# A change to a kernel

A Trainium2 kernel in raw Bass. Each change is traced through the code before it is run; then its result is given, and at the end why.

## The inputs

From the reference program:

~~~python
kernel_name = 'mk_gnn_resnorm_d2_gnn_r32_673f43'
_drawn_inputs = setup_inputs
def setup_inputs(seed: int=0):
    np.random.seed(seed)
    _w = jnp.asarray
    def _rec_inputs():
        import jax
        import jax.numpy as jnp
        _gk = jax.random.key(seed)
        x = 0.5001 + 0.2887 * jax.random.normal(jax.random.fold_in(_gk, 1), (3125, 128), jnp.float32)
        _s = jax.random.randint(jax.random.fold_in(_gk, 2), (50000,), 0, 3125, jnp.int32)
        _d = jax.random.randint(jax.random.fold_in(_gk, 3), (50000,), 0, 3125, jnp.int32)
        _loop = jnp.arange(3125, dtype=jnp.int32)
        src = jnp.concatenate([_s, _d, _loop])
        dst = jnp.concatenate([_d, _s, _loop])
        _o = jnp.argsort(dst, stable=True)
        src = src[_o]
        dst = dst[_o]
        edge_type_9 = jax.random.randint(jax.random.fold_in(_gk, 12), (103125,), 0, 9, jnp.int32)
        return (x, src, dst, edge_type_9)
    x, src, dst, edge_type_9 = _rec_inputs()
    def _L0_gnn_setup():
        import jax, jax.numpy as jnp
        import numpy as np
        N_NODES = 50000
        HIDDEN = 128
        N_REL = 9
        N_LAYERS = 3
        N_EDGES = 18750
        key = jax.random.key(seed)
        k1, k2, k3, k4, k5 = jax.random.split(key, 5)
        edge_index = jax.random.randint(k1, (2, N_EDGES), 0, N_NODES, dtype=jnp.int64 if jax.config.jax_enable_x64 else jnp.int32)
        edge_type = jax.random.randint(k2, (N_EDGES,), 0, N_REL, dtype=edge_index.dtype)
        embeddings = jax.random.uniform(k3, (N_NODES, HIDDEN), dtype=jnp.float32)
        weights = jax.random.uniform(k4, (N_LAYERS, N_REL, HIDDEN, HIDDEN), dtype=jnp.float32)
        biases = jax.random.uniform(k5, (N_LAYERS, N_REL, HIDDEN), dtype=jnp.float32)
        return {'edge_index': edge_index, 'edge_type': edge_type, 'embeddings': embeddings, 'weights': weights, 'biases': biases}
    _L0_gnn_all = _L0_gnn_setup()
    _L0_gnn_in = {k: v for k, v in _L0_gnn_all.items() if k in ('weights', 'biases')}
    del _L0_gnn_all
    def _L1_gnn_setup():
        import jax, jax.numpy as jnp
        import numpy as np
        N_NODES = 1250
        N_EDGES = 20000
        D_FEAT = 128
        key = jax.random.key(seed)
        k1, k2, k3, k4 = jax.random.split(key, 4)
        x = jax.random.normal(k1, (N_NODES, D_FEAT), dtype=jnp.float32)
        beta = jax.random.uniform(k2, (1,), dtype=jnp.float32)
        row = jax.random.randint(k3, (N_EDGES,), 0, N_NODES)
        col = (row + 1 + jax.random.randint(k4, (N_EDGES,), 0, N_NODES - 1)) % N_NODES
        edge_index = jnp.stack([row, col]).astype(jnp.int64)
        return {'x': x, 'beta': beta, 'edge_index': edge_index}
    _L1_gnn_all = _L1_gnn_setup()
    _L1_gnn_in = {k: v for k, v in _L1_gnn_all.items() if k in ('beta',)}
    del _L1_gnn_all
    return {'x': x, 'src': src, 'dst': dst, 'edge_type_9': edge_type_9, 'L0_gnn_weights': _L0_gnn_in['weights'], 'L0_gnn_biases': _L0_gnn_in['biases'], 'L1_gnn_beta': _L1_gnn_in['beta']}
def setup_inputs(seed=0):
    import zlib
    import numpy as np
    out = dict(_drawn_inputs(seed))
    spreads = {}
    factors = {}
    for name, (base, spread) in spreads.items():
        noise = np.random.default_rng([zlib.crc32(name.encode()), seed]).standard_normal(out[name].shape)
        drawn = base * np.exp(spread * noise) if base else spread * noise
        out[name] = jnp.asarray(drawn.astype(out[name].dtype))
    for name, factor in factors.items():
        out[name] = (out[name] * factor).astype(out[name].dtype)
    return out
~~~

## The kernel

This version passes the check below. Parts that the changes do not touch are left out, as marked.

~~~python
from contextlib import ExitStack
import concourse.bass as bass
from concourse import mybir
F32 = mybir.dt.float32
BF16 = mybir.dt.bfloat16
I32 = mybir.dt.int32
I16 = mybir.dt.int16
ALU = mybir.AluOpType
ACT = mybir.ActivationFunctionType
AX = mybir.AxisListType
P = 128
U = 8
HALF = 4
G = 2
RING = 24
BIG = 1.0e30
EPS = 1e-05
NO_ROW = 999
def gnn_program(nc, x, src, dst, edge_type, weights, biases, beta, out):
    N, D = x.shape
    E = src.shape[0]
    L, R = weights.shape[0], weights.shape[1]
    NB = -(-N // P)
    NP = NB * P
    LAST = N - (NB - 1) * P
    RF = R * D
    ET = -(-E // (P * U)) * U
    FULL = E // ET
    REST = E - FULL * ET
    assert D == P and FULL == P - 1 and G == 2
    NK = NB + 1
    PAD_ROW = NB * P
    GP = G * P
    NT = -(-(E + NB * (GP - 1)) // GP * G // U) * U
    NG = NT // G
    TW = NT + RING
    SLACK = P * ET - E
    assert (E + NB * (GP - 1)) // GP * G <= NT and NT + G * -(-SLACK // GP) <= TW
    SG = HALF // G
    SR = RING // HALF
    NS = NT // HALF
    LEAD = NS % SR + SR
    GP2 = SG * GP
    assert SG == 2 and RING % HALF == 0 and NT % HALF == 0 and SR % 2 == 0 and LEAD % 2 == 0
    PAYS = 4
    HL = 2 * D + 4
    G3 = 3 * D
    XC = RF // G3
    XB = 5
    XU = 5
    assert NB % XU == 0 and RF % G3 == 0
    table = nc.dram_tensor("sorted_edges", (P * TW, PAYS), I32, kind="Internal").ap()
    xt = nc.dram_tensor("x_of_type", (R * NP, D), F32, kind="Internal").ap()
    yt = nc.dram_tensor("attended_rows", (NP, HL), F32, kind="Internal").ap()
    with ExitStack() as ctx:
        def sb(name, shape, dt=F32):
            return ctx.enter_context(nc.sbuf_tensor(name, shape, dt))
        def sem(name):
            return ctx.enter_context(nc.semaphore(name))
# ... lines 60 to 65 left out
        maskb = sb("maskb", [P, P], BF16)
        zerob = sb("zerob", [P, 512], BF16)
        iota_r = sb("iota_r", [P, P])
        srt = sb("srt", [P, TW, PAYS], I32)
        rowf = sb("rowf", [P, TW])
        blk = sb("blk", [P, TW])
        iota_g = sb("iota_g", [P, NG])
        fresh = sb("fresh", [P, NG])
        hist = sb("hist", [P, NG + 1])
        blkc = sb("blkc", [P, NG], I32)
        blka = sb("blka", [P, NG], I32)
        betab = sb("betab", [P, 1])
        idx = sb("idx", [P, RING], I32)
        oh = sb("oh", [P, U, P])
        sm = sb("sm", [P, 12, NK])
        smi = sb("smi", [P, 2, NK], I32)
        wide = sb("wide", [P, TW], I32)
        nodes_i = wide[:, :]
        REGION = 27 * 1024
        region = sb("region", [P, REGION])
        used = [0]
        def part(words, dt=F32):
            a = region[:, used[0]:used[0] + words]
            used[0] += words
            assert used[0] <= REGION, used[0]
            return a if dt == F32 else a.bitcast(dt)
        eq = part(NK * ET // 2, BF16).rearrange("p (b t) -> p b t", b=NK)
        cum = part(NK * ET // 2, I16).rearrange("p (b t) -> p b t", b=NK)
        pay = part(ET * (PAYS + 1), I32).rearrange("p (t w) -> p t w", w=PAYS + 1)
        sring = part(U * (PAYS + 1), I32).rearrange("p (t w) -> p t w", w=PAYS + 1)
        keyb = part(ET // 2, BF16)
        pos = part(ET)
        posi = part(ET, I32)
        tmp, tmpi = blk[:, 0:ET], nodes_i[:, 0:ET]
        srci, dsti, typei = (hT[:, n * ET:(n + 1) * ET].bitcast(I32) for n in range(3))
        used[0] = 0
        grow = part(U * D).rearrange("p (u d) -> p u d", u=U)
        hblk = part(XU * P).rearrange("p (u d) -> p u d", u=XU)
        xst = part(XU * RF).rearrange("p (u w) -> p u w", u=XU)
        used[0] = 0
# ... lines 106 to 125 left out
        ps = ctx.enter_context(nc.psum_tensor("ps", [P, 8, 512], F32))
# ... lines 127 to 129 left out
        s_pool = sem("s_pool")
        s_d = sem("s_d")
        s_a = sem("s_a")
        s_t = sem("s_t")
        s_fill = sem("s_fill")
        s_sidx = sem("s_sidx")
        s_scat = [sem(f"s_scat{u}") for u in range(U)]
        s_srt = sem("s_srt")
        s_hb = sem("s_hb")
        s_xm = sem("s_xm")
        s_xe = sem("s_xe")
        s_xd = [sem(f"s_xd{u}") for u in range(XU)]
        s_idx = sem("s_idx")
# ... lines 143 to 162 left out
        marks = {}
        block = ctx.enter_context(nc.Block())
        def block_of(eng, offsets, k, most):
            return nc.values_load_multi_w_load_instructions(
                offsets[0:1, bass.ds(k * SG, SG)], engines=[eng.engine], min_val=0, max_val=most)[1]
        def reg_wait(eng, s, value):
            eng.wait_ge(s, value)
            eng.nop(nofuse=True)
        @block.vector
        def _(dve):
            steps = [0]
            def step(ins, mark=None):
                steps[0] += 1
                ins.then_inc(s_d, 1)
                dve.wait_ge(s_d, steps[0])
                if mark:
                    marks[mark] = steps[0]
            dve.sem_inc(s_used, U)
            dve.sem_inc(s_pv, SR)
            dve.sem_inc(s_xe, XB)
            dve.sem_inc(s_xm, XU * XC)
            nc_ = dve
            step(nc_.memset(srci, PAD_ROW))
            step(nc_.memset(dsti, 0))
            step(nc_.memset(typei, 0), "cleared")
            nc_.memset(zerob[:, :], 0.0)
            step(nc_.memset(srt[:, :, :], 0))
            step(nc_.memset(srt[:, :, 2:3], NO_ROW), "filler")
            dve.wait_ge(s_edges, 96)
            step(nc_.tensor_scalar(tmpi, srci, 7, None, ALU.arith_shift_right))
            step(nc_.tensor_copy(keyb, tmpi))
            step(nc_.tensor_scalar(posi, tmpi, float(NB - 1), -float(P), ALU.min, ALU.mult))
            step(nc_.tensor_tensor(pay[:, :, 2:3].rearrange("p t w -> p (t w)"), srci, posi, ALU.add))
            step(nc_.tensor_copy(pay[:, :, 1:2].rearrange("p t w -> p (t w)"), dsti))
            step(nc_.memset(pay[:, :, 3:4], 0))
            step(nc_.scalar_tensor_tensor(out=pay[:, :, 0:1].rearrange("p t w -> p (t w)"), in0=typei,
                                          scalar=float(NP), in1=dsti, op0=ALU.mult, op1=ALU.add))
            for b in range(NK):
                ins = nc_.tensor_scalar(eq[:, b, :], keyb, float(b), None, ALU.is_equal)
            step(ins)
# ... lines 203 to 212 left out
            step(nc_.tensor_copy(tot, ps[:, 1, 0:NK]), "totals")
# ... lines 214 to 221 left out
            step(nc_.tensor_tensor(off, off, prev, ALU.subtract))
            step(nc_.tensor_scalar(off, off, -1.0, None, ALU.add))
            step(nc_.memset(pos, 0.0))
            for b in range(NK):
                step(nc_.scalar_tensor_tensor(out=tmp, in0=cum[:, b, :], scalar=off[:, b:b + 1],
                                              in1=eq[:, b, :], op0=ALU.add, op1=ALU.mult))
                step(nc_.tensor_tensor(pos, pos, tmp, ALU.add))
            step(nc_.tensor_copy(posi, pos))
            step(nc_.tensor_scalar(tmpi, posi, P - 1, None, ALU.bitwise_and))
            step(nc_.tensor_scalar(posi, posi, 7, None, ALU.arith_shift_right))
            step(nc_.scalar_tensor_tensor(out=pay[:, :, 4:5].rearrange("p t w -> p (t w)"), in0=tmpi,
                                          scalar=float(TW), in1=posi, op0=ALU.mult, op1=ALU.add))
            for h in range(2):
                nc_.tensor_copy(sring[:, h * HALF:(h + 1) * HALF, :],
                                pay[:, h * HALF:(h + 1) * HALF, :]).then_inc(s_sidx, 1)
            with dve.Fori(0, ET // U - 1) as i:
                for h in range(2):
                    for u in range(h * HALF, (h + 1) * HALF):
                        dve.wait_ge(s_scat[u], i * 16 + 16)
                    dve.nop(nofuse=True)
                    nc_.tensor_copy(sring[:, h * HALF:(h + 1) * HALF, :],
                                    pay[:, bass.ds(i * U + (U + h * HALF), HALF), :]).then_inc(s_sidx, 1)
            dve.wait_ge(s_pool, 9)
            bg = blk[:, 0:NG]
            step(nc_.memset(bg, 0.0))
            step(nc_.tensor_scalar(te, te, 1.0 / G, None, ALU.mult))
            for b in range(NB - 1):
                step(nc_.scalar_tensor_tensor(out=bg, in0=iota_g[:, :], scalar=te[:, b:b + 1],
                                              in1=bg, op0=ALU.is_ge, op1=ALU.add))
            nc_.tensor_scalar(blkc[:, :], bg, float(P), None, ALU.mult)
            nc_.tensor_scalar(blka[:, :], bg, float(D + 1), None, ALU.mult)
            nc_.memset(hist[:, 0:1], BIG)
            step(nc_.tensor_tensor(fresh[:, 1:NG], bg[:, 1:NG], bg[:, 0:NG - 1], ALU.not_equal))
            nc_.memset(fresh[:, 0:1], BIG)
            step(nc_.tensor_scalar(fresh[:, 1:NG], fresh[:, 1:NG], 2 * BIG, -BIG, ALU.mult, ALU.add))
            dve.wait_ge(s_srt, 16)
            step(nc_.tensor_copy(rowf[:, :], srt[:, :, 2]))
            def put_idx(word, lo, h):
                nc_.tensor_copy(idx[:, h * HALF:(h + 1) * HALF],
                                srt[:, bass.ds(lo, HALF), word]).then_inc(s_idx, 1)
            for l in range(L):
                if l == 0:
                    for b in range(0, NB, 4):
# ... lines 265 to 275 left out
                def take_x(i, first):
                    for u in range(XU):
                        if not first:
                            reg_wait(dve, s_xd[u], i * 16 + 16 * (NB // XU) * l)
                        for c in range(XC):
                            dve.wait_ge(s_xm, i * (XU * XC) + (XU * XC + NB * XC * l + u * XC + c + 1))
                            nc_.tensor_tensor(xst[:, u, c * G3:(c + 1) * G3], ps[:, (u * XC + c) % XB, 0:G3],
                                              bias[:, l * RF + c * G3:l * RF + (c + 1) * G3],
                                              ALU.add).then_inc(s_xe, 1)
                if l:
                    for u in range(XU):
                        dve.wait_ge(s_xd[u], 16 * (NB // XU) * l)
                take_x(0, True)
                with dve.Fori(1, NB // XU) as i:
                    take_x(i, False)
                put_idx(0, 0, 0)
                put_idx(0, HALF, 1)
                with dve.Fori(0, NT // U) as i:
                    for u in range(U):
                        dve.wait_ge(s_used, i * U + (NT * l + u + 1))
                        nc_.tensor_scalar(oh[:, u, :], iota_r[:, :], rowf[:, bass.ds(i * U + u, 1)], None,
                                          ALU.is_equal).then_inc(s_oh, 1)
                        if u % HALF == HALF - 1:
                            reg_wait(dve, s_used, i * U + (U + NT * l + u + 1))
                            put_idx(0, i * U + (U - HALF + u + 1), u // HALF)
            dve.wait_ge(s_used, U + NT * L)
            for c in range(7):
                n = min(512, NP - 512 * c)
                ins = nc_.tensor_copy(hT[:, 512 * c:512 * c + n], ps[:, c, 0:n])
            step(ins, "sums")
            def layer_norm(z, y):
                for b in range(NB):
                    ins = nc_.bn_stats(stats[:, b, :], z[:, b, :])
# ... lines 309 to 350 left out
                                        None, ALU.mult)
            step(ins, "turned")
            for q in range(4):
                put_idx(1, q * HALF, q)
            def attend_step(k, j, on):
                s = j % 2
                later = k is not j
# ... lines 358 to 377 left out
                if 0 in on:
# ... lines 379 to 389 left out
                    if later or j >= 2:
                        dve.wait_ge(s_sl, k - 1)
                    reg_wait(dve, s_od, k + 1)
                    nc_.tensor_tensor(dif[:, s, :], new, old[:, s, :], ALU.subtract).then_inc(s_df, 1)
                    if later or j >= 2:
                        reg_wait(dve, s_tr, k - 1)
                    put_idx(1, k * HALF + 4 * HALF, (j + 4) % SR)
            for k in range(LEAD):
                attend_step(k, k, [t for t in (0, 4) if k >= t])
            with dve.Fori(0, (NS - LEAD) // SR) as i:
# ... lines 400 to 438 left out
        def _(sp):
            sp.wait_ge(s_d, marks["cleared"])
            for a, t in ((src, srci), (dst, dsti), (edge_type, typei)):
                sp.dma_start(t[0:FULL, :], a[0:FULL * ET].rearrange("(p t) -> p t", t=ET)).then_inc(s_edges, 16)
                sp.dma_start(t[FULL:P, 0:REST], a[FULL * ET:E].rearrange("(p t) -> p t", p=1)).then_inc(s_edges, 16)
            sp.dma_start(nodes[:, 0:NB - 1, :],
                         x[0:(NB - 1) * P, :].rearrange("(b p) d -> p b d", p=P)).then_inc(s_const, 16)
            sp.dma_start(nodes[0:LAST, NB - 1, :], x[(NB - 1) * P:N, :]).then_inc(s_const, 16)
            sp.dma_start(nodes[LAST:P, NB - 1, :], x[0:P - LAST, :]).then_inc(s_const, 16)
            sp.dma_start(wsb[:, :, :], weights.rearrange("l r e f -> e (l r) f")).then_inc(s_const, 16)
            sp.dma_start(bias[:, :], biases.rearrange("l r f -> (l r f)").partition_broadcast(P)).then_inc(s_const, 16)
            sp.dma_start(betab[:, :], beta.partition_broadcast(P)).then_inc(s_const, 16)
            sp.wait_ge(s_d, marks["filler"])
            sp.dma_start(table.rearrange("(p t) w -> p (t w)", p=P),
                         srt[:, :, :].rearrange("p t w -> p (t w)")).then_inc(s_fill, 16)
            for u in range(U):
                sp.wait_ge(s_scat[u], 16 * (ET // U))
            sp.dma_start(srt[:, :, :].rearrange("p t w -> p (t w)"),
                         table.rearrange("(p t) w -> p (t w)", p=P)).then_inc(s_srt, 16)
            xv = xt.rearrange("(r n) d -> n r d", r=R)
            for l in range(L):
                with sp.Fori(0, NB // XU) as i:
                    for u in range(XU):
                        sp.wait_ge(s_xe, i * (XU * XC) + (XB + NB * XC * l + (u + 1) * XC))
                        sp.dma_start(xv[bass.ds(i * (XU * P) + u * P, P), :, :],
                                     xst[:, u, :].rearrange("p (r d) -> p r d", r=R)).then_inc(s_xd[u], 16)
            sp.wait_ge(s_d, marks["rows"])
            sp.dma_start(yt.rearrange("(b p) w -> p b w", p=P), rows).then_inc(s_yt, 16)
            sp.wait_ge(s_d, marks["result"])
            sp.dma_start(out[0:(NB - 1) * P, :].rearrange("(b p) d -> p b d", p=P),
                         fin[:, 0:NB - 1, :]).then_inc(s_out, 16)
            sp.dma_start(out[(NB - 1) * P:N, :], fin[0:LAST, NB - 1, :]).then_inc(s_out, 16)
            sp.wait_ge(s_out, 32)
        @block.gpsimd
        def _(pool):
            nc_ = pool
            nc_.memset(ident[:, :], 0.0).then_inc(s_pool, 1)
            nc_.memset(ltri, 1.0).then_inc(s_pool, 1)
            nc_.memset(ones, 1.0).then_inc(s_pool, 1)
            nc_.iota(iota_r[:, :], pattern=[[1, P]], base=0, channel_multiplier=0,
                     allow_small_or_imprecise_dtypes=True).then_inc(s_pool, 1)
            nc_.iota(iota_g[:, :], pattern=[[1, NG]], base=0, channel_multiplier=0,
                     allow_small_or_imprecise_dtypes=True).then_inc(s_pool, 1)
            pool.wait_ge(s_pool, 5)
            nc_.affine_select(out=ident[:, :], in_=ident[:, :], compare_op=ALU.not_equal, fill=1.0, base=0,
                              pattern=[[-1, P]], channel_multiplier=1).then_inc(s_pool, 1)
            nc_.affine_select(out=ltri, in_=ltri, compare_op=ALU.is_gt, fill=0.0, base=0,
                              pattern=[[1, P]], channel_multiplier=-1).then_inc(s_pool, 1)
            pool.wait_ge(s_pool, 7)
            nc_.tensor_copy(identb[:, :], ident[:, :]).then_inc(s_pool, 1)
            nc_.tensor_scalar(maskb[:, :], ident[:, :], -BIG, None, ALU.mult).then_inc(s_pool, 1)
            pool.wait_ge(s_fill, 16)
            with pool.Fori(0, ET // U) as i:
                for u in range(U):
                    if u % HALF == 0:
                        reg_wait(pool, s_sidx, i * 2 + (u // HALF + 1))
                    pool.indirect_dma_start(
                        out=table, out_offset=bass.IndirectOffsetOnAxis(ap=sring[:, u, 4:5], axis=0),
                        in_=sring[:, u, 0:PAYS], in_offset=None).then_inc(s_scat[u], 16)
            def gather(source, to, slot):
                pool.indirect_dma_start(
                    out=to[:, slot, :], out_offset=None, in_=source,
                    in_offset=bass.IndirectOffsetOnAxis(ap=idx[:, slot:slot + 1], axis=0),
                ).then_inc(s_g[slot], 16)
            for l in range(L):
                for u in range(XU):
                    pool.wait_ge(s_xd[u], 16 * (NB // XU) * (l + 1))
                with pool.Fori(0, NT // U) as i:
                    for u in range(U):
                        if u % HALF == 0:
                            pool.wait_ge(s_idx, i * (U // HALF) + (l * (NT // HALF + 2) + u // HALF + 1))
                            reg_wait(pool, s_used, i * U + (NT * l + u + HALF))
                        gather(xt, grow, u)
            pool.wait_ge(s_yt, 16)
            for q in range(LEAD):
                pool.wait_ge(s_idx, L * (NT // HALF + 2) + q + 1)
                pool.wait_ge(s_pv, q + 1)
                for u in range(HALF):
                    gather(yt, gat, (q * HALF + u) % RING)
            with pool.Fori(0, (NS - LEAD) // SR) as i:
                for q in range(LEAD, LEAD + SR):
                    pool.wait_ge(s_idx, i * SR + (L * (NT // HALF + 2) + q + 1))
                    reg_wait(pool, s_pv, i * SR + (q + 1))
                    for u in range(HALF):
                        gather(yt, gat, (q * HALF + u) % RING)
        @block.tensor
        def _(pe):
            pe.wait_ge(s_pool, 8)
            pe.wait_ge(s_d, marks["counts"])
            pe.matmul(ps[:, 0, 0:NK], ltri, sm[:, 1, :], start=True, stop=True).then_inc(s_t, 1)
            pe.matmul(ps[:, 1, 0:NK], ones, sm[:, 1, :], start=True, stop=True).then_inc(s_t, 1)
            def turn(source):
                for b in range(NB):
                    mm = pe.transpose(ps[:, b // 4, (b % 4) * P:(b % 4 + 1) * P], source(b), ident[:, :])
                    if b % 4 == 3 or b == NB - 1:
                        mm.then_inc(s_t, 1)
            pe.wait_ge(s_const, 96)
            pe.wait_ge(s_d, marks["totals"])
            turn(lambda b: nodes[:, b, :])
            for l in range(L):
                pe.wait_ge(s_d, marks[f"features{l}"])
                with pe.Fori(0, NB // XU) as i:
                    for u in range(XU):
                        pe.wait_ge(s_hb, i * XU + (NB * l + u + 1))
                        for c in range(XC):
                            q = u * XC + c
                            pe.wait_ge(s_xe, i * (XU * XC) + (NB * XC * l + q + 1))
                            pe.matmul(ps[:, q % XB, 0:G3], hblk[:, u, :],
                                      wsb[:, l * R + 3 * c:l * R + 3 * c + 3, :].rearrange("p r d -> p (r d)"),
                                      start=True, stop=True).then_inc(s_xm, 1)
                pe.wait_ge(s_xe, XB + NB * XC * (l + 1))
                for c in range(7):
                    pe.matmul(ps[:, c, :], zerob[:, 0:P], zerob[:, :], start=True, stop=False,
                              skip_group_check=True)
                with pe.Fori(0, NT // U) as i:
                    for u in range(U):
                        if u % HALF == 0:
                            bs = block_of(pe, blkc, i * (U // HALF) + u // HALF, (NB - 1) * P)
                        pe.wait_ge(s_g[u], i * 16 + 16 * (NT // U * l + 1))
                        pe.wait_ge(s_oh, i * U + (NT * l + u + 1))
                        pe.matmul(agg[:, bass.ds(bs[u % HALF // G], P)], grow[:, u, :], oh[:, u, :], start=False,
                                  stop=False, skip_group_check=True).then_inc(s_used, 1)
# ... lines 561 to 621 left out
        def _(act):
            for l in range(L):
                act.wait_ge(s_d, marks[f"features{l}"])
                with act.Fori(0, NB // XU) as i:
                    for u in range(XU):
                        reg_wait(act, s_xm, i * (XU * XC) + (NB * XC * l + (u + 1) * XC))
                        act.copy(hblk[:, u, :], hT[:, bass.ds(i * (XU * P) + u * P, P)]).then_inc(s_hb, 1)
            act.wait_ge(s_d, marks["var0"])
            act.activation(mv[:, :, 1], mv[:, :, 1], ACT.Sqrt).then_inc(s_a, 1)
            act.wait_ge(s_d, marks["squares"])
            act.activation(sm[:, 10, 0:NB], sm[:, 9, 0:NB], ACT.Sqrt).then_inc(s_a, 1)
            act.wait_ge(s_d, marks["turned"])
            def attend_step(k, j, on):
                s = j % 2
                later = k is not j
                if 0 in on:
                    bs = block_of(act, blkc, k, (NB - 1) * P)
                    if later or j >= 2:
                        reg_wait(act, s_sc, k - 1)
                    for g in range(SG):
                        ins = act.copy(yb[:, s, g * P:(g + 1) * P], hT[:, bass.ds(bs[g], P)])
                    ins.then_inc(s_yb, 1)
                    act.wait_ge(s_tr, k + 1)
                    act.activation(gt[:, s, :], ps[:, s, :], ACT.Copy).then_inc(s_gt, 1)
                if 2 in on:
                    v = k - 2
                    act.wait_ge(s_pt, v + 1)
                    if later or j >= 4:
                        act.wait_ge(s_pv, v + (SR - 1))
                    act.activation(pt[:, s, :], ps[:, 4 + s, :], ACT.Copy).then_inc(s_pc, 1)
                if 1 in on:
                    v = k - 1
                    if later or j >= 3:
                        act.wait_ge(s_pt, v - 1)
                    reg_wait(act, s_nm, v + 1)
                    for g in range(SG):
                        ins = act.activation(pr[:, 1 - s, g * GP:(g + 1) * GP],
                                             ps[:, 3 - s, g * GP:(g + 1) * GP], ACT.Exp,
                                             bias=hist[:, bass.ds(v * SG + (g + 1), 1)])
                    ins.then_inc(s_ex, 1)
                    if later or j >= SR + 1:
                        act.wait_ge(s_ac, v * SG - (SR - 1) * SG)
                    act.wait_ge(s_df, v + 1)
                    act.activation(scl[:, (j - 1) % SR, :], dif[:, 1 - s, :], ACT.Exp).then_inc(s_sl, 1)
            for k in range(LEAD):
                attend_step(k, k, [t for t in (0, 1, 2) if k >= t])
            with act.Fori(0, (NS - LEAD) // SR) as i:
                for j in range(LEAD, LEAD + SR):
                    attend_step(i * SR + j, j, [0, 1, 2])
            for k in range(NS, NS + 2):
                attend_step(k, k - NS + LEAD + 2 * SR, [t for t in (1, 2) if k - t < NS])
            act.wait_ge(s_d, marks["weights"])
            act.activation(fold[:, 1:3, :], fold[:, 1:3, :], ACT.Exp).then_inc(s_a, 1)
            act.wait_ge(s_d, marks["var2"])
            act.activation(mv[:, :, 1], mv[:, :, 1], ACT.Sqrt).then_inc(s_a, 1)
_INS = ['x', 'src', 'dst', 'edge_type_9', 'L0_gnn_weights', 'L0_gnn_biases', 'L1_gnn_beta']
def kernel(**inputs):
# ... lines 679 to 684 left out
    for name in _INS:
        a = _np.ascontiguousarray(inputs[name])
        arrays[f"in_{name}_dram"] = a
        args.append(nc.dram_tensor(f"in_{name}_dram", a.shape, _mybir.dt.from_np(a.dtype), kind="ExternalInput").ap())
    n, d = inputs['x'].shape
    args.append(nc.dram_tensor("out_0_dram", (n, d), _mybir.dt.float32, kind="ExternalOutput").ap())
# ... lines 691 to 694 left out
~~~

## The check

Each version is built for the chip and then run in the instruction-level simulator with its race detector on. The run must end, and the outputs must be finite and agree with the reference within bounds. A version can fail by a data race, a semaphore race, a deadlock, NaN or inf, wrong values, a read of memory that it has not written, or a refusal by the build. The simulator fills memory that was never written with NaN and refuses most reads of bytes that still belong to an earlier tile.

## Change 1, to the kernel above

~~~diff
--- before.py
+++ after.py
@@ -3,6 +3,7 @@
 from concourse import mybir
 F32 = mybir.dt.float32
 BF16 = mybir.dt.bfloat16
+F16 = mybir.dt.float16
 I32 = mybir.dt.int32
 I16 = mybir.dt.int16
 ALU = mybir.AluOpType
@@ -15,7 +16,10 @@
 RING = 24
 BIG = 1.0e30
 EPS = 1e-05
-NO_ROW = 999
+SCAT = 16
+KR = 4
+ROW_BIT = 15
+DIGIT = 11
 def gnn_program(nc, x, src, dst, edge_type, weights, biases, beta, out):
     N, D = x.shape
     E = src.shape[0]
@@ -42,14 +46,21 @@
     LEAD = NS % SR + SR
     GP2 = SG * GP
     assert SG == 2 and RING % HALF == 0 and NT % HALF == 0 and SR % 2 == 0 and LEAD % 2 == 0
-    PAYS = 4
+    CP = ET // 2 // SCAT * SCAT
+    EP = ET - CP
+    HW = NT // 2
+    BLOCK_SHIFT = 10
+    BLOCK_MUL = -(-(1 << BLOCK_SHIFT) // NB)
+    assert CP <= REST and EP % U == 0 and U == 2 * KR and HW <= 512 and NT <= 1 << DIGIT
+    assert R * NP < 1 << ROW_BIT and ROW_BIT + 7 <= 2 * DIGIT
+    assert all(b * BLOCK_MUL >> BLOCK_SHIFT == b // NB for b in range(R * NB))
     HL = 2 * D + 4
     G3 = 3 * D
     XC = RF // G3
     XB = 5
     XU = 5
     assert NB % XU == 0 and RF % G3 == 0
-    table = nc.dram_tensor("sorted_edges", (P * TW, PAYS), I32, kind="Internal").ap()
+    table = nc.dram_tensor("scattered_edges", (P * NT, 1), I32, kind="Internal").ap()
     xt = nc.dram_tensor("x_of_type", (R * NP, D), F32, kind="Internal").ap()
     yt = nc.dram_tensor("attended_rows", (NP, HL), F32, kind="Internal").ap()
     with ExitStack() as ctx:
@@ -66,7 +77,9 @@
         maskb = sb("maskb", [P, P], BF16)
         zerob = sb("zerob", [P, 512], BF16)
         iota_r = sb("iota_r", [P, P])
-        srt = sb("srt", [P, TW, PAYS], I32)
+        tab = sb("tab", [P, NT], I32)
+        gix = sb("gix", [P, TW], I32)
+        nix = sb("nix", [P, TW], I32)
         rowf = sb("rowf", [P, TW])
         blk = sb("blk", [P, TW])
         iota_g = sb("iota_g", [P, NG])
@@ -79,8 +92,7 @@
         oh = sb("oh", [P, U, P])
         sm = sb("sm", [P, 12, NK])
         smi = sb("smi", [P, 2, NK], I32)
-        wide = sb("wide", [P, TW], I32)
-        nodes_i = wide[:, :]
+        wide = sb("wide", [P, TW])
         REGION = 27 * 1024
         region = sb("region", [P, REGION])
         used = [0]
@@ -91,12 +103,21 @@
             return a if dt == F32 else a.bitcast(dt)
         eq = part(NK * ET // 2, BF16).rearrange("p (b t) -> p b t", b=NK)
         cum = part(NK * ET // 2, I16).rearrange("p (b t) -> p b t", b=NK)
-        pay = part(ET * (PAYS + 1), I32).rearrange("p (t w) -> p t w", w=PAYS + 1)
-        sring = part(U * (PAYS + 1), I32).rearrange("p (t w) -> p t w", w=PAYS + 1)
+        pay = part(CP * 2, I32).rearrange("p (t w) -> p t w", w=2)
+        sring = part(SCAT * 2, I32).rearrange("p (t w) -> p t w", w=2)
         keyb = part(ET // 2, BF16)
         pos = part(ET)
         posi = part(ET, I32)
-        tmp, tmpi = blk[:, 0:ET], nodes_i[:, 0:ET]
+        word = part(ET, I32)
+        iota_s = part(NT // 2, F16)
+        used[0] = NK * ET // 2
+        cols = part((EP + KR) * 4)
+        few = part(2 * KR * 4).rearrange("p (h w) -> p h w", h=2)
+        oh_q = part(KR * P, F16).rearrange("p (u d q) -> p u d q", u=KR, d=2)
+        oh_s = part(KR * NT // 2, F16).rearrange("p (u s) -> p u s", u=KR)
+        assert used[0] <= NK * ET
+        tmps = (blk[:, 0:EP], blk[:, EP:2 * EP], wide[:, 0:EP], wide[:, EP:2 * EP])
+        assert EP >= CP and 2 * EP <= TW
         srci, dsti, typei = (hT[:, n * ET:(n + 1) * ET].bitcast(I32) for n in range(3))
         used[0] = 0
         grow = part(U * D).rearrange("p (u d) -> p u d", u=U)
@@ -132,8 +153,11 @@
         s_a = sem("s_a")
         s_t = sem("s_t")
         s_fill = sem("s_fill")
-        s_sidx = sem("s_sidx")
-        s_scat = [sem(f"s_scat{u}") for u in range(U)]
+        s_sidx = [sem(f"s_sidx{h}") for h in range(2)]
+        s_scat = [sem(f"s_scat{u}") for u in range(SCAT)]
+        s_few = sem("s_few")
+        s_cell = sem("s_cell")
+        s_put = sem("s_put")
         s_srt = sem("s_srt")
         s_hb = sem("s_hb")
         s_xm = sem("s_xm")
@@ -168,6 +192,10 @@
         def reg_wait(eng, s, value):
             eng.wait_ge(s, value)
             eng.nop(nofuse=True)
+        def store_x(eng, i, u):
+            xv = xt.rearrange("(r n) d -> n r d", r=R)
+            eng.dma_start(xv[bass.ds(i * (XU * P) + u * P, P), :, :],
+                          xst[:, u, :].rearrange("p (r d) -> p r d", r=R)).then_inc(s_xd[u], 16)
         @block.vector
         def _(dve):
             steps = [0]
@@ -178,6 +206,7 @@
                 if mark:
                     marks[mark] = steps[0]
             dve.sem_inc(s_used, U)
+            dve.sem_inc(s_put, KR)
             dve.sem_inc(s_pv, SR)
             dve.sem_inc(s_xe, XB)
             dve.sem_inc(s_xm, XU * XC)
@@ -186,17 +215,19 @@
             step(nc_.memset(dsti, 0))
             step(nc_.memset(typei, 0), "cleared")
             nc_.memset(zerob[:, :], 0.0)
-            step(nc_.memset(srt[:, :, :], 0))
-            step(nc_.memset(srt[:, :, 2:3], NO_ROW), "filler")
+            step(nc_.memset(gix[:, NT:TW], 0))
+            step(nc_.memset(nix[:, NT:TW], 0))
+            step(nc_.memset(tab[:, :], 0), "filler")
             dve.wait_ge(s_edges, 96)
-            step(nc_.tensor_scalar(tmpi, srci, 7, None, ALU.arith_shift_right))
-            step(nc_.tensor_copy(keyb, tmpi))
-            step(nc_.tensor_scalar(posi, tmpi, float(NB - 1), -float(P), ALU.min, ALU.mult))
-            step(nc_.tensor_tensor(pay[:, :, 2:3].rearrange("p t w -> p (t w)"), srci, posi, ALU.add))
-            step(nc_.tensor_copy(pay[:, :, 1:2].rearrange("p t w -> p (t w)"), dsti))
-            step(nc_.memset(pay[:, :, 3:4], 0))
-            step(nc_.scalar_tensor_tensor(out=pay[:, :, 0:1].rearrange("p t w -> p (t w)"), in0=typei,
-                                          scalar=float(NP), in1=dsti, op0=ALU.mult, op1=ALU.add))
+            step(nc_.tensor_scalar(posi, srci, 7, None, ALU.arith_shift_right))
+            step(nc_.tensor_copy(keyb, posi))
+            step(nc_.tensor_scalar(posi, posi, float(NB - 1), -float(P), ALU.min, ALU.mult))
+            step(nc_.tensor_tensor(posi, srci, posi, ALU.add))
+            step(nc_.scalar_tensor_tensor(out=word, in0=typei, scalar=float(NP), in1=dsti,
+                                          op0=ALU.mult, op1=ALU.add))
+            step(nc_.scalar_tensor_tensor(out=word, in0=posi, scalar=float(1 << ROW_BIT), in1=word,
+                                          op0=ALU.mult, op1=ALU.add))
+            step(nc_.tensor_scalar(word, word, 1.0, None, ALU.add))
             for b in range(NK):
                 ins = nc_.tensor_scalar(eq[:, b, :], keyb, float(b), None, ALU.is_equal)
             step(ins)
@@ -222,43 +253,100 @@
             step(nc_.tensor_tensor(off, off, prev, ALU.subtract))
             step(nc_.tensor_scalar(off, off, -1.0, None, ALU.add))
             step(nc_.memset(pos, 0.0))
-            for b in range(NK):
-                step(nc_.scalar_tensor_tensor(out=tmp, in0=cum[:, b, :], scalar=off[:, b:b + 1],
-                                              in1=eq[:, b, :], op0=ALU.add, op1=ALU.mult))
-                step(nc_.tensor_tensor(pos, pos, tmp, ALU.add))
-            step(nc_.tensor_copy(posi, pos))
-            step(nc_.tensor_scalar(tmpi, posi, P - 1, None, ALU.bitwise_and))
-            step(nc_.tensor_scalar(posi, posi, 7, None, ALU.arith_shift_right))
-            step(nc_.scalar_tensor_tensor(out=pay[:, :, 4:5].rearrange("p t w -> p (t w)"), in0=tmpi,
-                                          scalar=float(TW), in1=posi, op0=ALU.mult, op1=ALU.add))
-            for h in range(2):
-                nc_.tensor_copy(sring[:, h * HALF:(h + 1) * HALF, :],
-                                pay[:, h * HALF:(h + 1) * HALF, :]).then_inc(s_sidx, 1)
-            with dve.Fori(0, ET // U - 1) as i:
-                for h in range(2):
-                    for u in range(h * HALF, (h + 1) * HALF):
-                        dve.wait_ge(s_scat[u], i * 16 + 16)
-                    dve.nop(nofuse=True)
-                    nc_.tensor_copy(sring[:, h * HALF:(h + 1) * HALF, :],
-                                    pay[:, bass.ds(i * U + (U + h * HALF), HALF), :]).then_inc(s_sidx, 1)
-            dve.wait_ge(s_pool, 9)
-            bg = blk[:, 0:NG]
-            step(nc_.memset(bg, 0.0))
-            step(nc_.tensor_scalar(te, te, 1.0 / G, None, ALU.mult))
-            for b in range(NB - 1):
-                step(nc_.scalar_tensor_tensor(out=bg, in0=iota_g[:, :], scalar=te[:, b:b + 1],
-                                              in1=bg, op0=ALU.is_ge, op1=ALU.add))
-            nc_.tensor_scalar(blkc[:, :], bg, float(P), None, ALU.mult)
-            nc_.tensor_scalar(blka[:, :], bg, float(D + 1), None, ALU.mult)
-            nc_.memset(hist[:, 0:1], BIG)
-            step(nc_.tensor_tensor(fresh[:, 1:NG], bg[:, 1:NG], bg[:, 0:NG - 1], ALU.not_equal))
-            nc_.memset(fresh[:, 0:1], BIG)
-            step(nc_.tensor_scalar(fresh[:, 1:NG], fresh[:, 1:NG], 2 * BIG, -BIG, ALU.mult, ALU.add))
-            dve.wait_ge(s_srt, 16)
-            step(nc_.tensor_copy(rowf[:, :], srt[:, :, 2]))
-            def put_idx(word, lo, h):
+            def place(lo, n):
+                def term(b):
+                    nc_.scalar_tensor_tensor(out=tmps[b % 3][:, 0:n], in0=cum[:, b, lo:lo + n],
+                                             scalar=off[:, b:b + 1], in1=eq[:, b, lo:lo + n],
+                                             op0=ALU.add, op1=ALU.mult).then_inc(s_d, 1)
+                    steps[0] += 1
+                term(0)
+                for b in range(NK):
+                    before = steps[0]
+                    if b + 1 < NK:
+                        term(b + 1)
+                    dve.wait_ge(s_d, before)
+                    nc_.tensor_tensor(pos[:, lo:lo + n], pos[:, lo:lo + n], tmps[b % 3][:, 0:n],
+                                      ALU.add).then_inc(s_d, 1)
+                    steps[0] += 1
+                dve.wait_ge(s_d, steps[0])
+                step(nc_.tensor_copy(posi[:, lo:lo + n], pos[:, lo:lo + n]))
+            place(0, CP)
+            ti, tj = (t.bitcast(I32)[:, 0:CP] for t in tmps[0:2])
+            step(nc_.tensor_scalar(ti, posi[:, 0:CP], P - 1, None, ALU.bitwise_and))
+            step(nc_.tensor_scalar(tj, posi[:, 0:CP], 7, None, ALU.arith_shift_right))
+            nc_.tensor_copy(pay[:, :, 0], word[:, 0:CP])
+            step(nc_.scalar_tensor_tensor(out=pay[:, :, 1], in0=ti, scalar=float(NT), in1=tj,
+                                          op0=ALU.mult, op1=ALU.add), "cells")
+            place(CP, EP)
+            parts = [t.bitcast(I32) for t in tmps]
+            nc_.tensor_scalar(parts[0], posi[:, CP:ET], P - 1, None, ALU.bitwise_and)
+            nc_.tensor_scalar(parts[1], posi[:, CP:ET], 7, None, ALU.arith_shift_right)
+            nc_.tensor_scalar(parts[2], word[:, CP:ET], DIGIT, None, ALU.arith_shift_right)
+            step(nc_.tensor_scalar(parts[3], word[:, CP:ET], (1 << DIGIT) - 1, None, ALU.bitwise_and))
+            nc_.memset(cols[:, 4 * EP:], 0.0)
+            for n in range(4):
+                ins = nc_.tensor_copy(cols[:, 0:4 * EP].rearrange("p (t w) -> p t w", w=4)[:, :, n], parts[n])
+            step(ins)
+            def take_few(h, t):
+                nc_.tensor_copy(few[:, h, :], cols[:, bass.ds(t * 4, KR * 4)]).then_inc(s_few, 1)
+            take_few(0, 0)
+            with dve.Fori(0, EP // U) as i:
+                for u in range(U):
+                    h, k = u // KR, u % KR
+                    if k == 0:
+                        dve.wait_ge(s_few, i * 2 + (h + 1))
+                        dve.nop(nofuse=True)
+                    q, s, high, low = (few[:, h, 4 * k + n:4 * k + n + 1] for n in range(4))
+                    dve.wait_ge(s_put, i * U + (u + 1))
+                    nc_.tensor_scalar(oh_q[:, k, 0, :], iota_s[:, 0:P], q, high, ALU.is_equal, ALU.mult)
+                    nc_.tensor_scalar(oh_q[:, k, 1, :], iota_s[:, 0:P], q, low, ALU.is_equal, ALU.mult)
+                    nc_.tensor_scalar(oh_s[:, k, :], iota_s, s, None, ALU.is_equal).then_inc(s_cell, 1)
+                    if k == 1:
+                        reg_wait(dve, s_cell, i * U + u)
+                        take_few(1 - h, i * U + (h + 1) * KR)
+            dve.wait_ge(s_put, KR + EP)
+            for n in range(2):
+                nc_.tensor_copy(wide[:, n * HW:(n + 1) * HW], ps[:, n, 0:HW]).then_inc(s_d, 1)
+            steps[0] += 2
+            dve.wait_ge(s_d, steps[0])
+            for n in range(2):
+                ins = nc_.scalar_tensor_tensor(out=wide[:, n * HW:(n + 1) * HW], in0=wide[:, n * HW:(n + 1) * HW],
+                                               scalar=float(1 << DIGIT), in1=ps[:, 2 + n, 0:HW],
+                                               op0=ALU.mult, op1=ALU.add)
+            step(ins, "digits")
+            def find_blocks():
+                dve.wait_ge(s_pool, 10)
+                bg = blk[:, 0:NG]
+                step(nc_.memset(bg, 0.0))
+                step(nc_.tensor_scalar(te, te, 1.0 / G, None, ALU.mult))
+                for b in range(NB - 1):
+                    step(nc_.scalar_tensor_tensor(out=bg, in0=iota_g[:, :], scalar=te[:, b:b + 1],
+                                                  in1=bg, op0=ALU.is_ge, op1=ALU.add))
+                nc_.tensor_scalar(blkc[:, :], bg, float(P), None, ALU.mult)
+                nc_.tensor_scalar(blka[:, :], bg, float(D + 1), None, ALU.mult)
+                nc_.memset(hist[:, 0:1], BIG)
+                step(nc_.tensor_tensor(fresh[:, 1:NG], bg[:, 1:NG], bg[:, 0:NG - 1], ALU.not_equal))
+                nc_.memset(fresh[:, 0:1], BIG)
+                step(nc_.tensor_scalar(fresh[:, 1:NG], fresh[:, 1:NG], 2 * BIG, -BIG, ALU.mult, ALU.add))
+            def read_table():
+                dve.wait_ge(s_srt, 16)
+                g, v = gix[:, 0:NT], blk[:, 0:NT].bitcast(I32)
+                step(nc_.scalar_tensor_tensor(out=g, in0=wide[:, 0:NT], scalar=-1.0, in1=tab[:, :],
+                                              op0=ALU.add, op1=ALU.add))
+                step(nc_.tensor_scalar(v, g, ROW_BIT, None, ALU.arith_shift_right))
+                nc_.tensor_copy(rowf[:, 0:NT], v)
+                step(nc_.tensor_scalar(g, g, (1 << ROW_BIT) - 1, None, ALU.bitwise_and))
+                step(nc_.tensor_scalar(g, g, float(R * NP - 1), None, ALU.min))
+            def find_nodes():
+                g, v, w = gix[:, 0:NT], blk[:, 0:NT].bitcast(I32), tab[:, :]
+                step(nc_.tensor_scalar(v, g, 7, None, ALU.arith_shift_right))
+                step(nc_.tensor_scalar(w, v, float(BLOCK_MUL), None, ALU.mult))
+                step(nc_.tensor_scalar(v, w, BLOCK_SHIFT, None, ALU.arith_shift_right))
+                step(nc_.scalar_tensor_tensor(out=nix[:, 0:NT], in0=v, scalar=-float(NP), in1=g,
+                                              op0=ALU.mult, op1=ALU.add))
+            def put_idx(source, lo, h):
                 nc_.tensor_copy(idx[:, h * HALF:(h + 1) * HALF],
-                                srt[:, bass.ds(lo, HALF), word]).then_inc(s_idx, 1)
+                                source[:, bass.ds(lo, HALF)]).then_inc(s_idx, 1)
             for l in range(L):
                 if l == 0:
                     for b in range(0, NB, 4):
@@ -288,8 +376,13 @@
                 take_x(0, True)
                 with dve.Fori(1, NB // XU) as i:
                     take_x(i, False)
-                put_idx(0, 0, 0)
-                put_idx(0, HALF, 1)
+                if l == 0:
+                    find_blocks()
+                    read_table()
+                put_idx(gix, 0, 0)
+                put_idx(gix, HALF, 1)
+                if l == 0:
+                    find_nodes()
                 with dve.Fori(0, NT // U) as i:
                     for u in range(U):
                         dve.wait_ge(s_used, i * U + (NT * l + u + 1))
@@ -297,7 +390,7 @@
                                           ALU.is_equal).then_inc(s_oh, 1)
                         if u % HALF == HALF - 1:
                             reg_wait(dve, s_used, i * U + (U + NT * l + u + 1))
-                            put_idx(0, i * U + (U - HALF + u + 1), u // HALF)
+                            put_idx(gix, i * U + (U - HALF + u + 1), u // HALF)
             dve.wait_ge(s_used, U + NT * L)
             for c in range(7):
                 n = min(512, NP - 512 * c)
@@ -351,7 +444,7 @@
                                         None, ALU.mult)
             step(ins, "turned")
             for q in range(4):
-                put_idx(1, q * HALF, q)
+                put_idx(nix, q * HALF, q)
             def attend_step(k, j, on):
                 s = j % 2
                 later = k is not j
@@ -393,7 +486,7 @@
                     nc_.tensor_tensor(dif[:, s, :], new, old[:, s, :], ALU.subtract).then_inc(s_df, 1)
                     if later or j >= 2:
                         reg_wait(dve, s_tr, k - 1)
-                    put_idx(1, k * HALF + 4 * HALF, (j + 4) % SR)
+                    put_idx(nix, k * HALF + 4 * HALF, (j + 4) % SR)
             for k in range(LEAD):
                 attend_step(k, k, [t for t in (0, 4) if k >= t])
             with dve.Fori(0, (NS - LEAD) // SR) as i:
@@ -449,19 +542,27 @@
             sp.dma_start(bias[:, :], biases.rearrange("l r f -> (l r f)").partition_broadcast(P)).then_inc(s_const, 16)
             sp.dma_start(betab[:, :], beta.partition_broadcast(P)).then_inc(s_const, 16)
             sp.wait_ge(s_d, marks["filler"])
-            sp.dma_start(table.rearrange("(p t) w -> p (t w)", p=P),
-                         srt[:, :, :].rearrange("p t w -> p (t w)")).then_inc(s_fill, 16)
-            for u in range(U):
-                sp.wait_ge(s_scat[u], 16 * (ET // U))
-            sp.dma_start(srt[:, :, :].rearrange("p t w -> p (t w)"),
-                         table.rearrange("(p t) w -> p (t w)", p=P)).then_inc(s_srt, 16)
-            xv = xt.rearrange("(r n) d -> n r d", r=R)
-            for l in range(L):
+            cells = table.rearrange("(p t) w -> p (t w)", p=P)
+            sp.dma_start(cells, tab[:, :]).then_inc(s_fill, 16)
+            sp.wait_ge(s_d, marks["cells"])
+            for h in range(2):
+                sp.dma_start(sring[:, h * SCAT // 2:(h + 1) * SCAT // 2, :],
+                             pay[:, h * SCAT // 2:(h + 1) * SCAT // 2, :]).then_inc(s_sidx[h], 16)
+            with sp.Fori(0, CP // SCAT - 1) as i:
+                for h in range(2):
+                    for u in range(h * SCAT // 2, (h + 1) * SCAT // 2):
+                        reg_wait(sp, s_scat[u], i * 16 + 16)
+                    sp.dma_start(sring[:, h * SCAT // 2:(h + 1) * SCAT // 2, :],
+                                 pay[:, bass.ds(i * SCAT + (SCAT + h * SCAT // 2), SCAT // 2), :]
+                                 ).then_inc(s_sidx[h], 16)
+            for u in range(SCAT):
+                sp.wait_ge(s_scat[u], 16 * (CP // SCAT))
+            sp.dma_start(tab[:, :], cells).then_inc(s_srt, 16)
+            for l in range(1, L):
                 with sp.Fori(0, NB // XU) as i:
                     for u in range(XU):
                         sp.wait_ge(s_xe, i * (XU * XC) + (XB + NB * XC * l + (u + 1) * XC))
-                        sp.dma_start(xv[bass.ds(i * (XU * P) + u * P, P), :, :],
-                                     xst[:, u, :].rearrange("p (r d) -> p r d", r=R)).then_inc(s_xd[u], 16)
+                        store_x(sp, i, u)
             sp.wait_ge(s_d, marks["rows"])
             sp.dma_start(yt.rearrange("(b p) w -> p b w", p=P), rows).then_inc(s_yt, 16)
             sp.wait_ge(s_d, marks["result"])
@@ -479,22 +580,24 @@
                      allow_small_or_imprecise_dtypes=True).then_inc(s_pool, 1)
             nc_.iota(iota_g[:, :], pattern=[[1, NG]], base=0, channel_multiplier=0,
                      allow_small_or_imprecise_dtypes=True).then_inc(s_pool, 1)
-            pool.wait_ge(s_pool, 5)
+            nc_.iota(iota_s, pattern=[[1, NT]], base=0, channel_multiplier=0,
+                     allow_small_or_imprecise_dtypes=True).then_inc(s_pool, 1)
+            pool.wait_ge(s_pool, 6)
             nc_.affine_select(out=ident[:, :], in_=ident[:, :], compare_op=ALU.not_equal, fill=1.0, base=0,
                               pattern=[[-1, P]], channel_multiplier=1).then_inc(s_pool, 1)
             nc_.affine_select(out=ltri, in_=ltri, compare_op=ALU.is_gt, fill=0.0, base=0,
                               pattern=[[1, P]], channel_multiplier=-1).then_inc(s_pool, 1)
-            pool.wait_ge(s_pool, 7)
+            pool.wait_ge(s_pool, 8)
             nc_.tensor_copy(identb[:, :], ident[:, :]).then_inc(s_pool, 1)
             nc_.tensor_scalar(maskb[:, :], ident[:, :], -BIG, None, ALU.mult).then_inc(s_pool, 1)
             pool.wait_ge(s_fill, 16)
-            with pool.Fori(0, ET // U) as i:
-                for u in range(U):
-                    if u % HALF == 0:
-                        reg_wait(pool, s_sidx, i * 2 + (u // HALF + 1))
+            with pool.Fori(0, CP // SCAT) as i:
+                for u in range(SCAT):
+                    if u % (SCAT // 2) == 0:
+                        reg_wait(pool, s_sidx[u * 2 // SCAT], i * 16 + 16)
                     pool.indirect_dma_start(
-                        out=table, out_offset=bass.IndirectOffsetOnAxis(ap=sring[:, u, 4:5], axis=0),
-                        in_=sring[:, u, 0:PAYS], in_offset=None).then_inc(s_scat[u], 16)
+                        out=table, out_offset=bass.IndirectOffsetOnAxis(ap=sring[:, u, 1:2], axis=0),
+                        in_=sring[:, u, 0:1], in_offset=None).then_inc(s_scat[u], 16)
             def gather(source, to, slot):
                 pool.indirect_dma_start(
                     out=to[:, slot, :], out_offset=None, in_=source,
@@ -523,7 +626,7 @@
                         gather(yt, gat, (q * HALF + u) % RING)
         @block.tensor
         def _(pe):
-            pe.wait_ge(s_pool, 8)
+            pe.wait_ge(s_pool, 9)
             pe.wait_ge(s_d, marks["counts"])
             pe.matmul(ps[:, 0, 0:NK], ltri, sm[:, 1, :], start=True, stop=True).then_inc(s_t, 1)
             pe.matmul(ps[:, 1, 0:NK], ones, sm[:, 1, :], start=True, stop=True).then_inc(s_t, 1)
@@ -532,8 +635,22 @@
                     mm = pe.transpose(ps[:, b // 4, (b % 4) * P:(b % 4 + 1) * P], source(b), ident[:, :])
                     if b % 4 == 3 or b == NB - 1:
                         mm.then_inc(s_t, 1)
+            pe.wait_ge(s_d, marks["totals"])
+            for c in range(4):
+                pe.matmul(ps[:, c, :], zerob[:, 0:P], zerob[:, :], start=True, stop=False,
+                          skip_group_check=True)
+            with pe.Fori(0, EP // U) as i:
+                for u in range(U):
+                    k = u % KR
+                    pe.wait_ge(s_cell, i * U + (u + 1))
+                    for d in range(2):
+                        for n in range(2):
+                            mm = pe.matmul(ps[:, 2 * d + n, 0:HW], oh_q[:, k, d, :],
+                                           oh_s[:, k, n * HW:(n + 1) * HW], start=False, stop=False,
+                                           skip_group_check=True)
+                    mm.then_inc(s_put, 1)
             pe.wait_ge(s_const, 96)
-            pe.wait_ge(s_d, marks["totals"])
+            pe.wait_ge(s_d, marks["digits"])
             turn(lambda b: nodes[:, b, :])
             for l in range(L):
                 pe.wait_ge(s_d, marks[f"features{l}"])
@@ -626,6 +743,10 @@
                     for u in range(XU):
                         reg_wait(act, s_xm, i * (XU * XC) + (NB * XC * l + (u + 1) * XC))
                         act.copy(hblk[:, u, :], hT[:, bass.ds(i * (XU * P) + u * P, P)]).then_inc(s_hb, 1)
+                    if l == 0:
+                        for u in range(XU):
+                            reg_wait(act, s_xe, i * (XU * XC) + (XB + (u + 1) * XC))
+                            store_x(act, i, u)
             act.wait_ge(s_d, marks["var0"])
             act.activation(mv[:, :, 1], mv[:, :, 1], ACT.Sqrt).then_inc(s_a, 1)
             act.wait_ge(s_d, marks["squares"])
~~~

### Trace

1. The hunks in order.
- Constants: `F16`, `SCAT`, `KR`, `ROW_BIT`, `DIGIT` added; `NO_ROW` removed.
- Shapes: `CP`, `EP`, `HW`, `BLOCK_MUL`; `table` becomes (P*NT, 1).
- SBUF: `srt` replaced by `tab`, `gix`, `nix`; `wide` becomes F32.
- Region: `pay`, `sring`, `word`, `iota_s`; `cols`, `few`, `oh_q`, `oh_s` over `cum`; `tmps` over `blk` and `wide`.
- Semaphores: `s_sidx` split, `s_scat` to 16, `s_few`, `s_cell`, `s_put` added.
- `store_x` helper; DVE initial memsets and packing of `word`.
- DVE: `place`, the one-hot loop, evacuation of banks 0–3, and `find_blocks`, `read_table`, `find_nodes`, called after layer 0's `take_x`.
- `put_idx` takes a source tile.
- SP: sring DMAs, table read-back, x stores only for l ≥ 1.
- Pool: extra iota, counts shifted by one, scatter ring of 16.
- PE: zeroing of banks 0–3, one-hot matmuls, wait on "digits".
- ACT: layer 0's `store_x`.

2. Constants. N=3125, E=103125, NB=25, NP=3200, ET=808, FULL=127, REST=509, NT=856, NG=428, TW=880, NS=214, SR=6, LEAD=10. Then CP=400, EP=408, HW=428. The asserts hold: 400≤509, 408%8=0, 28800<32768, 22≤22. BLOCK_MUL=41; 24·41=984 gives 0, 25·41=1025 gives 1, 199·41=8159 gives 7, 224·41=9184 gives 8. All agree with b//25.

3. Can the packed word lose bits? A real word is at most 127·32768+28799+1, below 2^22. A pad has row 128 and word 4194305, so high=2048 and low=1. Both are exact in fp16, and the fp32 arithmetic stays below 2^24. An empty cell gives g=-1, row -1, and an index of 32767 clamped to 28799. No one-hot column matches, and that xt row lies inside the table. Exact.

4. Region overlap. `eq` is words 0–10504, `cum` to 21008, `pay` to 21808, `sring` to 21840, and `iota_s` ends at 25096 of 27648. `cols`, `few`, `oh_q` and `oh_s` take 10504–14408. They overwrite `cum` after the second `place` ended on a wait for every s_d increment. xst ends at 7424, clear of `pay` and `sring` while scatters still run. The SBUF total falls, since 14080 bytes of `srt` give way to 3424+2·3520.

5. Is `place` ordered? At b=0, term(0) and term(1) are issued and `before` covers term(0). At b=1, `before` covers term(1) and the first add. term(b+1) reuses the buffer read by add(b-2), which the wait at b-1 covered. At b=25 no term is issued, and the closing wait covers the last add. Ordered.

6. One-hot loop. `s_put` starts at 4. At i=0, u=0..3 pass, and u=4 waits for 5, one finished PE group, before reusing slot 0. `take_few(1, 4)` at u=1 waits for s_cell 1, and `take_few(0, 8)` at u=5 waits for 5, past the last read of that half. At i=25, u=4 needs s_few 52, and 1+50+1 increments exist. At i=50 the last fetch reads cols 1632–1647, which the tail memset wrote. The evacuation waits for 412=4+408. `iota_s` is written by Pool before s_pool 9; PE waits for 9 before the count matmuls, and the DVE line fetching those counts lies beside omitted lines, so that link is only partly printed.

7. PSUM. After "totals", `start=True` zero matmuls cover whole banks 0–3, so the bits are set and later `start=False` matmuls add. The Trainium skill's PSUM page says a matmul without `first_mm` accumulates where the bit is set. The transposes wait for "digits". The second evacuation takes one tensor input from PSUM and one from SBUF.

8. Scatter. SP fills halves of `sring`; the next fill waits for each s_scat of its half, 16 at i=0 and 384 at i=23. Pool waits for 16 through 400 on s_sidx. Columns 0–399 hold only real edges, so indices stay below P·NT. The read-back waits for 400 on all 16 semaphores.

9. ACT's store in layer 0: at i=0 five copies pass on the initial s_xm of 15, then ACT waits for s_xe 8, 11, …, 20, which DVE reaches from PE's matmuls. At i=1, DVE waits for s_xd[u]≥16, issued by ACT at i=0. No cycle appears.

10. The moved `find_blocks`: who reads `blkc`, and what orders it? It writes `nc_.tensor_scalar(blkc[:, :], bg, float(P), None, ALU.mult)`. Before the change this ran ahead of the printed layer loop, whose l=0 branch yields the "features0" mark, and PE waits for `marks["features0"]`. Now it runs after `take_x` of layer 0, later than that mark.

11. PE's layer 0 after the change: `pe.wait_ge(s_d, marks[f"features{l}"])`, the x matmuls, then `pe.wait_ge(s_xe, XB + NB * XC * (l + 1))`, value 5+75=80. DVE reaches 80 at its last `take_x` add, before `find_blocks` starts. Next come seven zero matmuls, then at i=0, u=0 `bs = block_of(pe, blkc, ...)`, an SBUF read of blkc[0, 0:2] into PE registers.

12. Could the later waits cover that load? `pe.wait_ge(s_g[u], ...)` and `pe.wait_ge(s_oh, ...)` stand after it in PE's stream. The gathers do depend on `put_idx(gix, 0, 0)`, which follows `find_blocks`, but the load at u=0 has already gone. PE's only DVE-side cover there is s_xe 80 and "features0", both earlier than the `blkc` write. The Trainium skill says the engines run in parallel and synchronise only through semaphores. Nothing orders the pair.

13. Timing. After s_xe 80, DVE runs about 26 serial steps before `blkc`, each ending in a wait, while PE has only seven matmuls. The load precedes the write, so the first block offsets come from unwritten bytes. At u=4 the next load follows matmuls that waited on s_g and s_oh, hence is ordered. ACT's `blkc` loads come after the layers and are safe.

14. Weighing. Steps 2–9 leave no failure in the printed lines. Step 12 gives an unordered PE read and DVE write of `blkc[0, 0:2]` on every schedule. The same load also reads never-written bytes, so a report of that kind is the rival; the race detector names the unordered pair, and the integer load itself need not object to its content. The forecast is a data race on `blkc`.

Verdict before the run: it fails with a data race (chance of passing: 5 in 100).

### Result

The version read memory that it had not written, or went out of bounds.

~~~text
RuntimeError: Attempt to read data for sbuf tensor blkc (id: 23) accessed memory that's uninitialized
~~~

## Trying a fix

Steps 10 to 13 found this fault. The message's `blkc` is the tile that PE's first layer-0 `block_of` reads after s_xe 80, before `find_blocks` writes it. PE needs a completion count for that write ahead of the load, so `find_blocks` can stay where the change moved it.

~~~diff
--- before.py
+++ after.py
@@ -328,5 +328,5 @@
                 step(nc_.tensor_tensor(fresh[:, 1:NG], bg[:, 1:NG], bg[:, 0:NG - 1], ALU.not_equal))
                 nc_.memset(fresh[:, 0:1], BIG)
-                step(nc_.tensor_scalar(fresh[:, 1:NG], fresh[:, 1:NG], 2 * BIG, -BIG, ALU.mult, ALU.add))
+                step(nc_.tensor_scalar(fresh[:, 1:NG], fresh[:, 1:NG], 2 * BIG, -BIG, ALU.mult, ALU.add), "blocks")
             def read_table():
                 dve.wait_ge(s_srt, 16)
@@ -665,4 +665,5 @@
                                       start=True, stop=True).then_inc(s_xm, 1)
                 pe.wait_ge(s_xe, XB + NB * XC * (l + 1))
+                reg_wait(pe, s_d, marks["blocks"])
                 for c in range(7):
                     pe.matmul(ps[:, c, :], zerob[:, 0:P], zerob[:, :], start=True, stop=False,
~~~

The mark counts a DVE step after the `blkc` write, and `reg_wait` holds PE's sequencer before the register loads. `find_blocks` needs only s_pool 10, which Pool reaches without PE, so no cycle arises. Later s_d increments follow the counted ones, and no memory is added. The remaining risk is a race or wrong value in code the aborted run never reached, such as an omitted user of `blk` or `wide`. Chance of passing: 84 in 100.

The patched version passed the check.

The run confirms that PE's load now waits for the `blkc` write, and the check reports no later fault behind it; the patched version was not run on a chip. It cures the fault. The wait also holds the seven zero matmuls, giving up their overlap with `find_blocks`; after them, before the loop, would do. "needs only s_pool 10" holds for the waits on other engines inside `find_blocks`, but it does not rule out a cycle alone: `take_x` ahead of it waits on `s_xm`, which PE raises before the new wait.

## Why change 1 failed

The deciding rule comes from the Trainium skill's overview: engines run in parallel and synchronise only through semaphores. Before the change `find_blocks`' lines ran ahead of the layer loop, so PE's wait for `marks["features0"]` covered the `blkc` write. The line that sets that mark is left out; after the change it must come before `take_x`, which otherwise would wait for matmuls that PE holds back until the mark. A chip would be harmed too: stale bytes would become PSUM column offsets (not run).

The trace in hindsight. Steps 10 to 13 found the cause and the place. Step 14 went wrong: "the race detector names the unordered pair, and the integer load itself need not object to its content" was assumed. The check's own text says that a read of memory not yet written is a failure by itself. Step 13 had already worked out that the load precedes the write by some 26 serial steps, so at the moment of the read there was no write yet to pair it with; the uninitialised read is met first. The ranking should have followed that.

Step 13's count of about 26 stands: a memset, a scaling and 24 block steps. The missing order holds on every schedule, as step 12 shows, but the early read rests on timing.

Step 6 left the `iota_s` link to DVE partly open. The patched version adds nothing there and passes, so the run settles it for the check only.

To carry over. When a producer is moved later on its engine, list the waits ahead of each consumer's first read, register loads included, and check that one follows the new place. If the read comes before the first write ever made to its bytes on the likely timing, expect the unwritten-read report ahead of a race report.
